# A change to a kernel

A Trainium2 kernel in raw Bass. Each change is traced through the code before it is run; then its result is given, and at the end why.

## The inputs

From the reference program:

~~~python
kernel_name = 'mk_xattn_ffn_d1_seqx_r8_4426e5'
~~~

The reference program's inputs, by name, type and shape:

~~~text
x: float32 [64, 128, 128]
ctx_1024: float32 [64, 120, 128]
mask_BxS2_bf0: bool [64, 120]
L0_xattn_Wq: float32 [128, 128]
L0_xattn_bq: float32 [128]
L0_xattn_Wk: float32 [128, 128]
L0_xattn_bk: float32 [128]
L0_xattn_Wv: float32 [128, 128]
L0_xattn_bv: float32 [128]
L0_xattn_Wo: float32 [128, 128]
L0_xattn_bo: float32 [128]
L0_ffn_Wr: float32 [8, 128]
L0_ffn_W1: float32 [8, 128, 512]
L0_ffn_b1: float32 [8, 512]
L0_ffn_W2: float32 [8, 512, 128]
L0_ffn_b2: float32 [8, 128]
~~~

## The kernel

This version passes the check below. Parts that the changes do not touch are left out, as marked.

~~~python
from contextlib import ExitStack
import concourse.bass as bass
from concourse import mybir
F32 = mybir.dt.float32
F32R = mybir.dt.float32r
U32 = mybir.dt.uint32
I32 = mybir.dt.int32
BF16 = mybir.dt.bfloat16
ALU = mybir.AluOpType
ACT = mybir.ActivationFunctionType
AX = mybir.AxisListType
P = 128
MASKED = -float(2**100)
EPS = 1e-5
class At:
    def __init__(self, pair, parity):
        self.pair, self.parity = pair, parity
# ... lines 18 to 20 left out
    def count(self, each, more=0):
        return self.pair * (2 * each) + (self.parity * each + more)
    def uses(self, each, more=0):
        return self.pair * each + (each + more)
def moe_attention(nc, x, ctx, mask, Wq, bq, Wk, bk, Wv, bv, Wo, bo, Wr, W1, b1, W2, b2, out):
    B, S, D = x.shape
    KL = ctx.shape[1]
    E, _, HID = W1.shape
    H, DH = 16, 8
    G, J = 4, 4
    R = 32
    HI2, MHI, MLO, MSK = 16, 24, 25, 26
    NCH = B // 2
    HC = HID // P
    TB = 512
    NTOK = B * S
    TN = TB // P
    NT = (2 * NTOK + E * (TB - 1)) // TB
    REGION = NTOK + TB
    SPARE = E * REGION
    ROW = D + 4
    NOWHERE = 1 << 20
# ... lines 43 to 48 stand in the diff
        two = lambda name: [sem(f"{name}{k}") for k in range(2)]
        xres = sb("xres", [P, B, D])
        x2s = sb("x2s", [P, N2])
# ... lines 52 to 60 stand in the diff
        qb = [sb(f"qb{k}", [P, 2, G, J, S], F32R) for k in range(2)]
        kb = [sb(f"kb{k}", [P, G, J, K2], F32R) for k in range(2)]
        vs_all = [sb(f"vs{k}", [P, 2, H, R]) for k in range(2)]
        vs = [v[0:KL] for v in vs_all]
        NP = 4
        pt_all = [sb(f"pt{k}", [P, J, S]) for k in range(NP)]
        pt = [p[0:KL] for p in pt_all]
# ... lines 68 to 72 left out
        onT = sb("onT", [P, S])
        wq3 = [sb(f"wq{k}", [P, G, J, R], F32R) for k in ("hi", "lo")]
        wk3 = [sb(f"wk{k}", [P, G, J, R], F32R) for k in ("hi", "lo")]
        wst = ots[1][:].rearrange("p g (j r) -> p g j r", j=J)
        wraw = sb("wraw", [P, 4, D])
        brow = sb("brow", [3, 2, D])
# ... lines 79 to 85 stand in the diff
        keep = sb("keep", [3, 1])
        rowsel = [sb(f"rowsel{k}", [P, 1]) for k in "qk"]
        bvb = sb("bvb", [P, 2, D])
        bob = sb("bob", [P, D])
        ident = sb("ident", [P, P])
        wrT = sb("wrT", [P, E])
        wrraw = sb("wrraw", [E, D])
# ... lines 93 to 104 stand in the diff
        tsum = sb("tsum", [P, 2])
        tinv = sb("tinv", [P, 2])
        tidx = sb("tidx", [P, 2, 8], U32)
# ... lines 108 to 112 left out
        before = sb("before", [P, E], BF16)
# ... lines 114 to 121 left out
        posi = [sb(f"posi{k}", [P, 4], I32) for k in range(2)]
# ... lines 123 to 153 left out
        bank = [st.enter_context(nc.psum_tensor(f"bank{k}", [P, 512], F32)) for k in range(8)]
        wide = bank[0:3]
        scores = bank[3:5]
        heads = bank[5]
        small = bank[6:8]
        w_in, w_in2 = sem("w_in"), sem("w_in2")
        x_in, ctx_in = two("x_in"), two("ctx_in")
        mask_in, mask_f, mask_dram = sem("mask_in"), sem("mask_f"), sem("mask_dram")
        mask_row = two("mask_row")
# ... lines 163 to 169 stand in the diff
        v_full, v_taken = sem("v_full"), sem("v_taken")
        mx_done, nm_full, nm_split = sem("mx_done"), sem("nm_full"), sem("nm_split")
        b_full, exp_done, pv_done = sem("b_full"), sem("exp_done"), sem("pv_done")
        ot_taken, ott_full, rc_done, on_done = sem("ot_taken"), sem("ott_full"), sem("rc_done"), sem("on_done")
        ont_full, ont_taken, wo_full, x1_done = sem("ont_full"), sem("ont_taken"), sem("wo_full"), sem("x1_done")
        x2t_full, x2t_taken, rl_full, rl_taken = sem("x2t_full"), sem("x2t_taken"), sem("rl_full"), sem("rl_taken")
        top_max, top_sub, top_exp, top_chain, routed = (sem(k) for k in ("top_max", "top_sub", "top_exp", "top_chain", "routed"))
        pos_full, pos_taken, pos_chain, pos_done, hot_done, kept = (
            sem(k) for k in ("pos_full", "pos_taken", "pos_chain", "pos_done", "hot_done", "kept"))
        scat, rows2, ids_done = two("scat"), sem("rows2"), sem("ids_done")
        zrow_done, spare_done, b_in = sem("zrow_done"), sem("spare_done"), sem("b_in")
        wraw_in, wsplit, wsave = sem("wraw_in"), sem("wsplit"), sem("wsave")
        cnt_full, tables, tail_done = sem("cnt_full"), sem("tables"), sem("tail_done")
        x_tile, w_tile, y_out = two("x_tile"), two("w_tile"), two("y_out")
        xt_full, xt_hi, xt_lo, id_done = sem("xt_full"), sem("xt_hi"), sem("xt_lo"), sem("id_done")
        h_full, h_hi, h_val, h_lo = sem("h_full"), sem("h_hi"), sem("h_val"), sem("h_lo")
        yt_full, yt_taken, yr_full, yr_taken = sem("yt_full"), sem("yt_taken"), sem("yr_full"), sem("yr_taken")
        y_in, fin_a, fin_b = two("y_in"), sem("fin_a"), sem("fin_b")
        xd = nc.dram_tensor("xd", (SPARE + TB, ROW), F32, kind="Internal").ap()
# ... lines 189 to 191 left out
        out_done = sem("out_done")
# ... lines 193 to 209 left out
        def alone(eng, semaphore, value):
            if not isinstance(value, int):
                value = eng.to_reg(value)
                eng.wait_ge(ident_done, 2)
            eng.wait_ge(semaphore, value)
        def exists(s, back):
            return s is None or 0 <= s + back < NCH
        block = st.enter_context(nc.Block())
        @block.sync
        def _(sp):
# ... lines 220 to 230 left out
            def load(c):
                sp.dma_start(xres[:, bass.ds(c.count(2), 2), :],
                             x[bass.ds(c.count(2), 2), :, :].rearrange("b s d -> s b d")).then_inc(x_in[c.parity], 16)
                sp.dma_start(ctxin[c.parity][:, :, :],
                             ctx[bass.ds(c.count(2), 2), :, :].rearrange("b s d -> s b d")).then_inc(ctx_in[c.parity], 16)
# ... lines 236 to 241 left out
            sp.dma_start(xd[SPARE:SPARE + TB, :].rearrange("(p n) w -> p n w", p=P), zrows[:, :, :]).then_inc(spare_done, 16)
            def slot(s, n):
# ... lines 244 to 250 left out
                if exists(n, 2):
                    c = s + 2
                    if n is None or n >= 0:
# ... lines 254 to 260 stand in the diff
                    load(s + 3)
                if exists(n, 1):
                    c = s + 1
                    for ready, dense, blocks, done in ((2, ks, kb, kblk), (4, qs, qb, qblk)):
                        sp.wait_ge(w_free, c.count(12, ready))
                        if n is not None and n < 1:
                            sp.wait_ge(pool_done, 4)
                        for j in range(J):
                            src, dst = (x[c.parity][R * j:R * j + R] for x in (dense, blocks))
                            if blocks is qb:
                                src, dst = src.rearrange("p b g q -> p (b g) q"), dst.rearrange("p b g j q -> p (b g) j q")
                            sp.dma_start(dst[:, :, j, :].bitcast(F32), src.bitcast(F32)).then_inc(done[c.parity], 16)
                    sp.wait_ge(nm_split, c.count(2, 2))
                    sp.wait_ge(qblk[c.parity], c.uses(64))
# ... lines 275 to 284 left out
            for e in range(E):
                row = sp.value_load(tab_t[0:1, e:e + 1], min_val=0, max_val=SPARE - TB)
                sp.dma_start(xd[bass.ds(row, TB), :].rearrange("(p n) w -> p n w", p=P), zrows[:, :, :]).then_inc(tail_done, 16)
            for k in range(2):
                sp.wait_ge(scat[k], 64 * (NCH // 2))
# ... lines 290 to 332 left out
        def _(pool):
            g = nc.gpsimd
            g.memset(ident[:, :], 0.0).then_inc(ident_done, 1)
# ... lines 336 to 347 left out
            g.memset(zrows[:, :, D:D + 1].bitcast(I32), NOWHERE).then_inc(zrow_done, 1)
            for k in range(2):
                g.memset(rows[k][:, :, :, D:ROW], 0.0).then_inc(kept, 1)
            g.iota(eidx[:, :], [[1, E]], base=0, channel_multiplier=0, allow_small_or_imprecise_dtypes=True).then_inc(kept, 1)
            g.iota(region[:, :], [[REGION, E]], base=0, channel_multiplier=0, allow_small_or_imprecise_dtypes=True).then_inc(kept, 1)
            g.iota(idf[:, :], [[S, 2], [NTOK, 2]], base=0, channel_multiplier=1, allow_small_or_imprecise_dtypes=True).then_inc(kept, 1)
# ... lines 354 to 356 left out
            def slot(s, n):
                if n in WSLOTS:
# ... lines 359 to 361 left out
                        pool.wait_ge(wsave, 16 * e)
                    g.tensor_scalar(wsp[:, 0], hid[:], 1.0, 0.0, ALU.mult, ALU.add).then_inc(wsplit, 1)
                    pool.wait_ge(wsplit, 2 * e + 1)
# ... lines 365 to 378 stand in the diff
                    for b in range(2):
# ... lines 380 to 392 stand in the diff
                    rw = rows[r.parity]
                    g.tensor_scalar(rw[:, :, 1, 0:D], rw[:, :, 0, 0:D], 1.0, 0.0, ALU.mult, ALU.add).then_inc(rows2, 1)
                    g.tensor_scalar(rw[:, :, :, D:D + 1].bitcast(I32).rearrange("p b k a -> p (b k a)"), idf[:, :], 1.0, 0.0, ALU.mult, ALU.add).then_inc(rows2, 1)
# ... lines 396 to 401 stand in the diff
                alone(pool, yr_taken, t.count(1, 1))
                for j in range(TN):
                    g.indirect_dma_start(yd, bass.IndirectOffsetOnAxis(ap=idt[k][:, j:j + 1], axis=0), yrow[k][:, j, :], None,
                                         bounds_check=2 * NTOK - 1, oob_is_err=False).then_inc(y_out[k], 16)
            def tile(t, n):
                k = t.parity
                if n != NT:
                    alone(pool, x_tile[k], t.uses(16))
                    if n is None or n >= 2:
                        alone(pool, y_out[k], t.uses(64, -64))
                    g.tensor_copy(idt[k][:, :], xrow[k][:, :, D:D + 1].bitcast(I32).rearrange("p n a -> p (n a)")).then_inc(id_done, 1)
# ... lines 413 to 418 left out
        def _(dve):
            v = nc.vector
            chain = [0]
            def link(ins):
                chain[0] += 1
                ins.then_inc(dve_chain, 1)
                dve.wait_ge(dve_chain, chain[0])
            def put(ins):
                chain[0] += 1
                ins.then_inc(dve_chain, 1)
            put(v.memset(wst[:], 0.0))
            for k in range(4):
                put(v.memset(bst[k][:], 0.0))
            put(v.memset(mv[:], 1.0))
            put(v.memset(stats[:], 1.0))
# ... lines 434 to 439 stand in the diff
            put(v.memset(bst[0][:, :, :, MSK:MSK + 1], 1.0))
            put(v.memset(bst[1][:, :, :, MHI:MLO + 1], 1.0))
            dve.wait_ge(mask_in, 16)
            v.tensor_copy(maskf[:, :], masku[:, :]).then_inc(mask_f, 1)
            dve.wait_ge(ident_done, 2)
            idv = ident[:, :].rearrange("p (j r) -> p j r", j=J)
            for k, r0 in ((0, 16), (1, 8)):
                put(v.tensor_reduce(rowsel[k][:, :], idv[:, :, r0:r0 + 8], op=ALU.add, axis=AX.XY))
# ... lines 448 to 453 left out
            for k in range(2):
# ... lines 455 to 457 left out
                src = bst[3] if k == 1 else bst[0]
# ... lines 459 to 469 left out
            v.tensor_copy(wrT[:, :], small[0][:, 0:E]).then_inc(prep, 1)
# ... lines 471 to 475 left out
            def normalise(m, first):
                s, k = m
                src = small[0][:, :].rearrange("p (h r) -> p h r", h=H)
                dve.wait_ge(ott_full, s.count(2, k + 1))
                if not first:
                    dve.wait_ge(on_done, s.count(2, k))
                v.reciprocal(rden[:].rearrange("p g j -> p (g j)"), src[:, :, DH]).then_inc(rc_done, 1)
                dve.wait_ge(rc_done, s.count(2, k + 1))
                if not first:
                    dve.wait_ge(ont_full, s.count(2, k))
                v.tensor_tensor(on[:], src[:, :, 0:DH],
                                rden[:].rearrange("p g (j a) -> p (g j) a", a=1).to_broadcast([P, H, DH]),
                                ALU.mult).then_inc(on_done, 1)
            def residual(m):
                s, k = m
                dve.wait_ge(wo_full, s.count(2, k + 1))
                dve.wait_ge(xbo_done, s.count(1, 0 if k < 0 else 1))
                xb = xres[:, bass.ds(s.count(2, k), 1), :].rearrange("p a d -> p (a d)")
                v.tensor_tensor(xb, small[1][:, 0:D], xb, ALU.add).then_inc(x1_done, 1)
# ... lines 495 to 502 stand in the diff
                def unsplit(u):
# ... lines 504 to 530 stand in the diff
                    dve.wait_ge(x_in[f.parity], f.uses(16))
                    todo += [(b, xres[:, bass.ds(f.count(2, b), 1), :]) for b in range(2)]
                if exists(n, -1):
                    dve.wait_ge(x1_done, s.count(2))
                    todo += [(2 + b, xres[:, bass.ds(s.count(2, b - 2), 1), :]) for b in range(2)]
                if todo:
                    if n != -2:
                        dve.wait_ge(ln_done, (s + 2).count(1))
                    for b, src in todo:
                        last = v.bn_stats(stats[:, b, :], src.rearrange("p a d -> p (a d)"))
                    last.then_inc(ln_chain, 1)
                    alone(dve, ln_chain, (s + 2).count(LN, 1))
                    for b, src in todo:
                        last = v.bn_aggr(mv[:, b, :], stats[:, b, :])
                    last.then_inc(ln_chain, 1)
                    dve.wait_ge(ln_chain, (s + 2).count(LN, 2))
                    v.tensor_scalar(ve[:, :], mv[:, :, 1], EPS, None, ALU.add).then_inc(ln_chain, 1)
                def best(u):
                    b, gg = divmod(u, G)
# ... lines 550 to 570 stand in the diff
                        r = s + -1
                        dve.wait_ge(scat[r.parity], r.uses(64, -64))
                        dve.wait_ge(rl_full, s.count(1, -1))
                    for b, src in todo:
                        dst = xn[s.parity][:, b, :] if b < 2 else rows[1 - s.parity][:, b - 2, 0, 0:D]
                        last = v.tensor_scalar(dst, src.rearrange("p a d -> p (a d)"), mv[:, b, 0:1], rstd[:, b:b + 1],
                                               ALU.subtract, ALU.mult)
                    last.then_inc(ln_done, 1)
                if exists(n, -2):
# ... lines 580 to 582 left out
                    v.tensor_tensor(place[:], small[1][:, 16:16 + 2 * E].rearrange("p (b e) -> p b e", b=2),
                                    region[:].rearrange("p (a e) -> p a e", a=1).to_broadcast([P, 2, E]), ALU.add).then_inc(pos_taken, 1)
                    v.tensor_tensor(before[:, :], before[:, :], taken2[:, :], ALU.add).then_inc(pos_chain, 1)
                    dve.wait_ge(pos_taken, r.count(1, 1))
                    for b in range(2):
                        last = v.tensor_tensor(placed[:, 2 * b:2 * b + 2, :], hot[:, b, :, :],
                                               place[:, b:b + 1, :].to_broadcast([P, 2, E]), ALU.mult)
                    last.then_inc(pos_chain, 1)
                    dve.wait_ge(pos_chain, r.count(C, 2))
                    v.tensor_reduce(posf[:, :], placed[:], op=ALU.add, axis=AX.X).then_inc(pos_chain, 1)
                    dve.wait_ge(pos_chain, r.count(C, 3))
                    if exists(n, -4):
# ... lines 595 to 600 stand in the diff
                    normalise((s, 0), n == 0)
                if exists(n, 1):
                    for u in range(4, 8):
                        best(u)
                if exists(n, 0):
                    residual((s, 0))
                if exists(n, -1):
                    alone(dve, rl_full, s.count(1))
# ... lines 609 to 617 left out
                    last.then_inc(rl_taken, 1)
                    v.tensor_tensor(topd[:], top[:], top[:, :, 0:1].to_broadcast([P, 2, E]), ALU.subtract).then_inc(top_sub, 1)
                if exists(n, 1):
                    dve.wait_ge(nm_full, c.count(1, 1))
                    nsrc = small[0][0:J * G * 2, 0:S]
                    v.tensor_scalar(negm[k][:, 0, :], nsrc, -1.0, None, ALU.mult).then_inc(nm_split, 1)
                    dve.wait_ge(nm_split, c.count(2, 1))
                    v.scalar_tensor_tensor(negm[k][:, 1, :], nsrc, -1.0, negm[k][:, 0, :], ALU.mult, ALU.subtract).then_inc(nm_split, 1)
                if exists(n, -1):
                    dve.wait_ge(rl_taken, s.count(1))
                    v.tensor_copy(pick[:, :].rearrange("p (b k) -> p b k", b=2), tidx[:, :, 0:2]).then_inc(top_chain, 1)
                    dve.wait_ge(top_exp, s.count(1))
                    v.tensor_reduce(tsum[:, :], tope[:], op=ALU.add, axis=AX.X).then_inc(top_chain, 1)
# ... lines 631 to 652 left out
            for k, step in enumerate((1, 2, 4)):
                old, new = cum[k], cum[k + 1]
# ... lines 655 to 666 left out
            def lower(t, c):
                dve.wait_ge(h_val, t.count(HC, c + 1))
                v.tensor_tensor(hhl[:, 1, c, :], hid[:, c % 2, :], hhl[:, 0, c, :], ALU.subtract).then_inc(h_lo, 1)
            def lower_x(t):
                dve.wait_ge(xt_hi, t.count(1, 1))
                v.tensor_tensor(xTl[:, :], bank[4][:, :], xTh[:, :], ALU.subtract).then_inc(xt_lo, 1)
            def rows_out(t, first):
                dve.wait_ge(yr_full, t.count(1, 1))
                if not first:
                    dve.wait_ge(y_out[t.parity], t.uses(64, -64))
# ... lines 677 to 688 left out
            def combine(q):
                dve.wait_ge(y_in[q.parity], q.uses(32))
                for i, done in enumerate((fin_a, fin_b)):
                    if i:
                        dve.wait_ge(fin_a, q.count(1, 1))
                    for b in range(TN):
                        xb = xres[:, bass.ds(q.count(TN, b), 1), :].rearrange("p a d -> p (a d)")
                        last = v.scalar_tensor_tensor(xb, yin[i][q.parity][:, b, :],
                                                      prob[:, bass.ds(q.count(TN, b), 1), i:i + 1].rearrange("p a k -> p (a k)"),
                                                      xb, ALU.mult, ALU.add)
                    last.then_inc(done, 1)
            with dve.Fori(0, B // TN // 2) as pair:
                for k in range(2):
                    combine(At(pair, k))
# ... lines 703 to 730 stand in the diff
                            act.wait_ge(pv_done, s.count(8, t - NP + 1))
                        elif n != 0:
# ... lines 733 to 740 stand in the diff
                        act.wait_ge(x2t_full, s.count(1))
                        if n != 1:
                            act.wait_ge(rl_full, s.count(1, -1))
                        a.activation(x2s[:, :], small[0][:, 0:N2], ACT.Copy).then_inc(x2t_taken, 1)
# ... lines 745 to 757 stand in the diff
                act.wait_ge(pv_done, s.count(8, 4 * b + 4))
                if n != 0:
                    act.wait_ge(ott_full, s.count(2, b - 1))
                a.activation(ots[b][:].rearrange("p g q -> p (g q)"), heads[:, :], ACT.Copy).then_inc(ot_taken, 1)
            def take_on(s, k):
                act.wait_ge(ont_full, s.count(2, k + 1))
                if isinstance(s.pair, int) and s.count(2, k) == 0:
                    pass
                else:
                    act.wait_ge(wo_full, s.count(2, k))
                a.activation(onT[:, :], small[1][:, 0:S], ACT.Copy).then_inc(ont_taken, 1)
            slots(act, slot)
            def upper_x(t):
                act.wait_ge(xt_full, t.count(1, 1))
                a.activation(xTh[:, :], bank[4][:, :], ACT.Copy).then_inc(xt_hi, 1)
            def tile(t, n):
# ... lines 774 to 778 left out
                act.wait_ge(w_tile[k], t.uses(32))
# ... lines 780 to 790 left out
                a.activation(yT[:, :], bank[5][:, :], ACT.Identity, bias=btile[k][:, HC:HC + 1]).then_inc(yt_taken, 1)
            tiles(act, tile)
        @block.tensor
        def _(pe):
            t_ = nc.tensor
# ... lines 796 to 798 left out
            t_.transpose(small[0][:, 0:E], wrraw[:, :], ident[0:E, 0:E]).then_inc(wr_T, 1)
            nb = E * (HC + 1)
            t_.transpose(small[0][:, E:E + nb], braw[:, :], ident[0:nb, 0:nb]).then_inc(wr_T, 1)
# ... lines 802 to 809 stand in the diff
                    pe.wait_ge(w_free, 1)
                if u == 0:
                    pe.wait_ge(hl_done, c.count(1, 1))
                    pe.wait_ge(mask_row[k], c.uses(16))
                for gg in range(2):
                    g = 2 * (u % 2) + gg
                    dst = wide[u % 3][:, gg * width:(gg + 1) * width]
                    hi, lo = (w[:, g].rearrange("p j r -> p (j r)") for w in halves)
                    t_.matmul(dst, hi, xcTh[k][:, cols], start=True, stop=False)
                    t_.matmul(dst, hi, xcTl[k][:, cols], start=False, stop=False)
                    t_.matmul(dst, lo, xcTh[k][:, cols], start=False, stop=False)
                    if u < 2:
                        last = t_.matmul(dst, am[0:3, g].rearrange("p j r -> p (j r)"), augx[k][0:3, :], start=False, stop=True)
                    else:
                        last = t_.matmul(dst, am[0:2, g].rearrange("p j r -> p (j r)"), ones2[0:2, :], start=False, stop=True)
                last.then_inc(w_full, 1)
            def values(c, n):
                if n == 0:
                    pe.wait_ge(nm_split, 2)
                elif n != -1:
                    pe.wait_ge(on_done, (c + -1).count(2))
                for b in range(2):
                    last = t_.matmul(small[0][0:KL, b * D:(b + 1) * D],
                                     xcT[c.parity][:, N2 + b * KL:N2 + (b + 1) * KL], wraw[:, 2, :], start=True, stop=True)
                last.then_inc(v_full, 1)
# ... lines 835 to 839 left out
            def turn_on(s, k):
                pe.wait_ge(on_done, s.count(2, k + 1))
                t_.transpose(small[1][:, 0:S], on[:].rearrange("p h d -> p (h d)"), ident[:, :]).then_inc(ont_full, 1)
            def project_out(s, k):
                pe.wait_ge(ont_taken, s.count(2, k + 1))
                t_.matmul(small[1][:, 0:D], onT[:, :], wraw[:, 3, :], start=True, stop=True).then_inc(wo_full, 1)
            def by_query(c, u, n):
                b, g = divmod(u, G)
                if u == 0:
                    pe.wait_ge(kblk[c.parity], c.uses(64))
                pe.wait_ge(w_free, c.count(12, 4 + max(u - 2, 0)))
                t_.matmul(wide[(4 + u) % 3][:, 0:J * KL].rearrange("p (j k) -> p j k", j=J), qs[c.parity][:, b, g, :],
                          kb[c.parity][:, g, :, b * KL:(b + 1) * KL], start=True, stop=True).then_inc(w_full, 1)
            def by_key(s, t, n):
                b, g = divmod(t, G)
                if t == 0:
                    pe.wait_ge(mrow[s.parity], s.uses(128))
# ... lines 857 to 869 left out
            def slot(s, n):
                c = s + 1
                if exists(n, 1):
                    project(c, 0, n)
                if exists(n, -1):
                    if n == NCH:
                        pe.wait_ge(x2t_taken, NCH - 1)
                    else:
                        pe.wait_ge(nm_split, s.count(2, 2))
# ... lines 879 to 904 stand in the diff
                            pe.wait_ge(rl_taken, NCH)
                        pe.wait_ge(top_chain, s.count(6, -6))
                        for b in range(2):
                            dst = small[1][:, 16 + b * E:16 + (b + 1) * E]
                            t_.matmul(dst, tri[:, :], taken[:, b, :], start=True, stop=False)
                            last = t_.matmul(dst, ones[:, :], before[:, :], start=False, stop=b == 0)
# ... lines 911 to 932 stand in the diff
                        pe.wait_ge(on_done, s.count(2, 1 if exists(n, 0) else 0))
                        for b in range(2):
                            last = t_.transpose(small[0][:, b * S:(b + 1) * S], rows[1 - s.parity][:, b, 0, 0:D], ident[:, :])
                        last.then_inc(x2t_full, 1)
                    if exists(n, 0) and t == 6:
                        project_out(s, 0)
                    if exists(n, -1) and t == 7:
                        pe.wait_ge(x2t_taken, s.count(1))
                        pe.wait_ge(x1_done, s.count(2, 1 if exists(n, 0) else 0))
                        for b in range(2):
                            last = t_.matmul(small[1][:, b * E:(b + 1) * E], x2s[:, b * S:(b + 1) * S],
                                             wrT[:, :], start=True, stop=True)
                        last.then_inc(rl_full, 1)
                if exists(n, 1):
                    pe.wait_ge(w_free, c.count(12, 12))
                    if n == -1:
                        pe.wait_ge(v_taken, 1)
                    elif n == 0:
                        pe.wait_ge(on_done, 1)
# ... lines 952 to 972 stand in the diff
            t_.matmul(small[0][:, 0:E], ones[:, :], before[:, :], start=True, stop=True).then_inc(cnt_full, 1)
            def turn_x(t):
                k = t.parity
                pe.wait_ge(x_tile[k], t.uses(16))
# ... lines 977 to 990 left out
            def tile(t, n):
                k = t.parity
                if n == 0:
                    pe.wait_ge(pv_done, 8 * NCH)
                    turn_x(t)
                if n != NT:
                    pe.wait_ge(xt_lo, t.count(1, 1))
                    pe.wait_ge(w_tile[k], t.uses(32))
# ... lines 999 to 1037 left out
~~~

## The check

Each version is built for the chip and then run in the instruction-level simulator with its race detector on. The run must end, and the outputs must be finite and agree with the reference within bounds. A version can fail by a data race, a semaphore race, a deadlock, NaN or inf, wrong values, a read of memory that it has not written, or a refusal by the build. The simulator fills memory that was never written with NaN and refuses most reads of bytes that still belong to an earlier tile.

## Change 1, to the kernel above

~~~diff
--- before.py
+++ after.py
@@ -43,6 +43,7 @@
     SCALE = float(DH) ** -0.5
     N2 = 2 * S
     K2 = 2 * KL
+    KW = 256
     with ExitStack() as st:
         sb = lambda name, shape, dt=F32: st.enter_context(nc.sbuf_tensor(name, shape, dt))
         sem = lambda name: st.enter_context(nc.semaphore(name))
@@ -52,9 +53,9 @@
         ctxin = [sb(f"ctxin{k}", [KL, 2, D]) for k in range(2)]
         xn = [sb(f"xn{k}", [P, 2, D]) for k in range(2)]
         rows = [sb(f"rows{k}", [P, 2, 2, ROW]) for k in range(2)]
-        xcT = [sb(f"xcT{k}", [P, N2 + K2]) for k in range(2)]
-        xcTh = [sb(f"xcTh{k}", [P, N2 + K2], F32R) for k in range(2)]
-        xcTl = [sb(f"xcTl{k}", [P, N2 + K2], F32R) for k in range(2)]
+        xcT = [sb(f"xcT{k}", [P, N2 + KW]) for k in range(2)]
+        xcTh = [sb(f"xcTh{k}", [P, N2 + KW], F32R) for k in range(2)]
+        xcTl = [sb(f"xcTl{k}", [P, N2 + KW], F32R) for k in range(2)]
         part = [sb(f"part{k}", [P, 2 * N2], F32R) for k in range(2)]
         qs = [sb(f"qs{k}", [P, 2, G, S], F32R) for k in range(2)]
         ks = [sb(f"ks{k}", [P, G, K2], F32R) for k in range(2)]
@@ -79,7 +80,7 @@
         bst = [p[0:3].rearrange("p g (j r) -> p g j r", j=J) for p in pt_all]
         augw = part[0][0:3, :].rearrange("p (g j r) -> p g j r", g=G, j=J)
         aug = [sb(f"aug{k}", [3, G, J, R], F32R) for k in "qk"]
-        augx = [sb(f"augx{k}", [3, K2], F32R) for k in range(2)]
+        augx = [sb(f"augx{k}", [3, KW], F32R) for k in range(2)]
         ones2 = sb("ones2", [2, N2], F32R)
         masku = sb("masku", [B, KL], mask.dtype)
         maskf = sb("maskf", [B, KL], F32R)
@@ -93,12 +94,11 @@
         stats = sb("stats", [P, 4, 6])
         mv = sb("mv", [P, 4, 2])
         ve = sb("ve", [P, 4])
-        y0 = sb("y0", [P, 4])
-        y1 = sb("y1", [P, 4])
-        y3 = sb("y3", [P, 4])
-        lnv = sb("lnv", [P, 4])
-        y2 = sb("y2", [P, 4])
-        rstd = sb("rstd", [P, 4])
+        nve = sb("nve", [P, 4])
+        vbits = sb("vbits", [P, 4], I32)
+        ys = [sb(f"y{k}", [P, 4]) for k in range(2)]
+        yy = sb("yy", [P, 4])
+        vyy = sb("vyy", [P, 4])
         top = sb("top", [P, 2, 8])
         topd = sb("topd", [P, 2, 8])
         tope = sb("tope", [P, 2, 8])
@@ -163,7 +163,7 @@
         ident_done, pool_done = sem("ident_done"), sem("pool_done")
         prep = sem("prep")
         wr_T, prep2 = sem("wr_T"), sem("prep2")
-        ln_done, ln_chain, ln_log, ln_act, dve_chain = (sem(k) for k in ("ln_done", "ln_chain", "ln_log", "ln_act", "dve_chain"))
+        ln_done, ln_chain, dve_chain = sem("ln_done"), sem("ln_chain"), sem("dve_chain")
         tx_full, tx_taken, hi_done, hl_done, xbo_done = (sem(k) for k in ("tx_full", "tx_taken", "hi_done", "hl_done", "xbo_done"))
         w_full, w_part, w_free = sem("w_full"), sem("w_part"), sem("w_free")
         qblk, kblk, mrow = two("qblk"), two("kblk"), two("mrow")
@@ -254,7 +254,7 @@
                         sp.wait_ge(w_full, s.count(12, 4))
                     if n is not None and n < 0:
                         sp.wait_ge(prep, 1)
-                    sp.dma_start(augx[c.parity][2:3, :].bitcast(F32).rearrange("a (b k) -> a b k", b=2),
+                    sp.dma_start(augx[c.parity][2:3, 0:K2].bitcast(F32).rearrange("a (b k) -> a b k", b=2),
                                  maskd.bitcast(F32)[bass.ds(c.count(2), 2), :].rearrange("(a b) k -> a b k", a=1)).then_inc(mask_row[c.parity], 16)
                 if exists(n, 3) and n != -2:
                     sp.wait_ge(tx_full, s.count(1, 2))
@@ -365,14 +365,6 @@
                     g.tensor_tensor(wsp[:, 1], hid[:], wsp[:, 0], ALU.subtract).then_inc(wsplit, 1)
                 if exists(n, 2):
                     c = s + 2
-                    k = c.parity
-                    pool.wait_ge(tx_taken, c.count(1, 1))
-                    if n is None or n >= 0:
-                        alone(pool, w_full, s.count(12, 4))
-                    g.tensor_scalar(xcTh[k][:, :], xcT[k][:, :], 1.0, 0.0, ALU.mult, ALU.add).then_inc(hi_done, 1)
-                    alone(pool, hi_done, c.count(1, 1))
-                    g.tensor_tensor(xcTl[k][:, :], xcT[k][:, :], xcTh[k][:, :], ALU.subtract).then_inc(hl_done, 1)
-                if exists(n, 2):
                     if n == -2:
                         pool.wait_ge(w_in2, 48)
                     alone(pool, ln_done, c.count(1, 1))
@@ -380,13 +372,6 @@
                         xb = xres[:, bass.ds(c.count(2, b), 1), :]
                         last = g.tensor_tensor(xb, xb, bob[:, :].rearrange("p (a d) -> p a d", a=1), ALU.add)
                     last.then_inc(xbo_done, 1)
-                if exists(n, -2):
-                    r = s + -2
-                    alone(pool, pos_done, r.count(1, 1))
-                    for bk in range(4):
-                        g.indirect_dma_start(xd, bass.IndirectOffsetOnAxis(ap=posi[r.parity][:, bk:bk + 1], axis=0),
-                                             rows[r.parity][:, bk // 2, bk % 2, :], None,
-                                             bounds_check=SPARE - 1, oob_is_err=False).then_inc(scat[r.parity], 16)
                 if exists(n, -1):
                     r = s + -1
                     alone(pool, ln_done, r.count(1, 4))
@@ -396,6 +381,21 @@
                     alone(pool, rows2, r.count(3, 2))
                     g.tensor_scalar(idf[:, :], idf[:, :], 1.0, float(N2), ALU.mult, ALU.add).then_inc(rows2, 1)
                     alone(pool, rows2, r.count(3, 3))
+                if exists(n, 2):
+                    k = c.parity
+                    pool.wait_ge(tx_taken, c.count(1, 1))
+                    if n is None or n >= 0:
+                        alone(pool, w_full, s.count(12, 4))
+                    g.tensor_scalar(xcTh[k][:, :], xcT[k][:, :], 1.0, 0.0, ALU.mult, ALU.add).then_inc(hi_done, 1)
+                    alone(pool, hi_done, c.count(1, 1))
+                    g.tensor_tensor(xcTl[k][:, :], xcT[k][:, :], xcTh[k][:, :], ALU.subtract).then_inc(hl_done, 1)
+                if exists(n, -2):
+                    r = s + -2
+                    alone(pool, pos_done, r.count(1, 1))
+                    for bk in range(4):
+                        g.indirect_dma_start(xd, bass.IndirectOffsetOnAxis(ap=posi[r.parity][:, bk:bk + 1], axis=0),
+                                             rows[r.parity][:, bk // 2, bk % 2, :], None,
+                                             bounds_check=SPARE - 1, oob_is_err=False).then_inc(scat[r.parity], 16)
             slots(pool, slot)
             def scatter(t):
                 k = t.parity
@@ -434,6 +434,7 @@
             put(v.memset(ones2[:].bitcast(F32), 1.0))
             for k in range(2):
                 put(v.memset(augx[k][:].bitcast(F32), 1.0))
+                put(v.memset(xcT[k][:, N2 + K2:N2 + KW], 0.0))
                 link(v.memset(vs[k][:], 0.0))
                 put(v.memset(vs[k][:, :, :, DH:DH + 1], 1.0))
             put(v.memset(bst[2][:, :, :, MSK:MSK + 1], MASKED))
@@ -495,8 +496,7 @@
             def slot(s, n):
                 c = s + 1
                 k = c.parity
-                LN = 7
-                lnbase = (s + 2).count(LN)
+                LN = 14
                 if exists(n, 1) and (n is None or n >= 1):
                     dve.wait_ge(b_full, s.count(8))
                     dve.wait_ge(pv_done, s.count(8))
@@ -504,27 +504,25 @@
                     dve.wait_ge(w_part, c.count(4, u + 1))
                     gs = slice(2 * (u % 2), 2 * (u % 2) + 2)
                     if u < 2:
-                        views = ks[k][:, gs, :], wide[u % 3][:, 0:2 * K2], part[u % 2][:, 0:2 * K2]
-                        views = (views[0], *(w.rearrange("p (g n) -> p g n", g=2) for w in views[1:]))
+                        views = ks[k][:, gs, :], *(w[:, 0:2 * KW].rearrange("p (g n) -> p g n", g=2)[:, :, 0:K2]
+                                                   for w in (wide[u % 3], part[u % 2]))
                     else:
                         views = qs[k][:, :, gs, :], *(w[:, 0:2 * N2].rearrange("p (g b q) -> p b g q", g=2, b=2)
                                                       for w in (wide[u % 3], part[u % 2]))
                     v.tensor_tensor(*views, ALU.subtract).then_inc(w_free, 1)
-                if exists(n, 1):
-                    unsplit(0)
-                    unsplit(1)
-                if exists(n, -1):
-                    normalise((s, -1), False)
-                if exists(n, 1):
-                    unsplit(2)
-                    unsplit(3)
-                if exists(n, -1):
-                    residual((s, -1))
-                if exists(n, 1):
+                def add_values():
                     dve.wait_ge(v_full, c.count(1, 1))
                     v.tensor_tensor(vs[k][:, :, :, 0:DH].rearrange("p b h d -> p (b h) d"),
                                     small[0][0:KL, 0:2 * D].rearrange("p (b h d) -> p (b h) d", b=2, h=H),
                                     bvb[0:KL].rearrange("p b (h d) -> p (b h) d", h=H), ALU.add).then_inc(v_taken, 1)
+                if exists(n, 1):
+                    unsplit(0)
+                if exists(n, -1):
+                    normalise((s, -1), False)
+                if exists(n, 1):
+                    unsplit(1)
+                if exists(n, -1):
+                    residual((s, -1))
                 todo = []
                 if exists(n, 2):
                     f = s + 2
@@ -550,21 +548,40 @@
                     dve.wait_ge(w_full, c.count(12, 5 + u))
                     v.tensor_reduce(mx[:, :, b, gg], wide[(4 + u) % 3][:, 0:J * KL].rearrange("p (j k) -> p j k", j=J),
                                     op=ALU.max, axis=AX.X).then_inc(w_free, 1)
-                if exists(n, 1):
-                    if n is None or n >= 0:
-                        dve.wait_ge(nm_full, c.count(1))
-                    best(0)
-                    best(1)
+                def newton(k):
+                    if not todo:
+                        return
+                    dve.wait_ge(ln_chain, (s + 2).count(LN, 3 + k))
+                    if k == 0:
+                        v.tensor_scalar(nve[:, :], ve[:, :], -0.5, None, ALU.mult)
+                        last = v.tensor_scalar(vbits[:, :], ve[:, :].bitcast(I32), 1, None, ALU.logical_shift_right)
+                    elif k == 1:
+                        last = v.tensor_scalar(ys[0][:, :].bitcast(I32), vbits[:, :], -1.0, float(0x5F3759DF), ALU.mult, ALU.add)
+                    elif k % 3 == 2:
+                        last = v.tensor_tensor(yy[:, :], ys[(k - 2) // 3 % 2][:, :], ys[(k - 2) // 3 % 2][:, :], ALU.mult)
+                    elif k % 3 == 0:
+                        last = v.tensor_tensor(vyy[:, :], yy[:, :], nve[:, :], ALU.mult)
+                    else:
+                        old, new = (k - 4) // 3 % 2, 1 - (k - 4) // 3 % 2
+                        last = v.scalar_tensor_tensor(ys[new][:, :], vyy[:, :], 1.5, ys[old][:, :], ALU.add, ALU.mult)
+                    last.then_inc(ln_chain, 1)
+                rstd = ys[1]
+                newton(0)
+                if exists(n, 1):
+                    unsplit(2)
+                newton(1)
+                newton(2)
+                newton(3)
+                if exists(n, 1):
+                    unsplit(3)
+                newton(4)
+                newton(5)
+                if exists(n, 1):
+                    add_values()
+                for step in range(6, 11):
+                    newton(step)
                 if todo:
-                    dve.wait_ge(ln_act, (s + 2).count(1, 1))
-                    v.tensor_tensor(y1[:, :], y0[:, :], y0[:, :], ALU.mult).then_inc(ln_chain, 1)
-                    dve.wait_ge(ln_chain, (s + 2).count(LN, 4))
-                    v.tensor_tensor(y2[:, :], y1[:, :], ve[:, :], ALU.mult).then_inc(ln_chain, 1)
-                    dve.wait_ge(ln_chain, (s + 2).count(LN, 5))
-                    v.tensor_scalar(y3[:, :], y2[:, :], -0.5, 1.5, ALU.mult, ALU.add).then_inc(ln_chain, 1)
-                    dve.wait_ge(ln_chain, (s + 2).count(LN, 6))
-                    v.tensor_tensor(rstd[:, :], y3[:, :], y0[:, :], ALU.mult).then_inc(ln_chain, 1)
-                    dve.wait_ge(ln_chain, (s + 2).count(LN, 7))
+                    dve.wait_ge(ln_chain, (s + 2).count(LN, 14))
                     if exists(n, 2) and (n is None or n >= 0):
                         dve.wait_ge(tx_full, s.count(1, 1))
                     if exists(n, -3):
@@ -595,6 +612,10 @@
                         dve.wait_ge(scat[r.parity], r.uses(64, -64))
                     v.tensor_copy(posi[r.parity][:, :], posf[:, :]).then_inc(pos_done, 1)
                 if exists(n, 1):
+                    if n is None or n >= 0:
+                        dve.wait_ge(nm_full, c.count(1))
+                    best(0)
+                    best(1)
                     best(2)
                     best(3)
                 if exists(n, 0):
@@ -703,28 +724,21 @@
         @block.scalar
         def _(act):
             a = nc.scalar
+            def halve(c, u, n):
+                if n == -1 and u == 0:
+                    act.wait_ge(prep, 1)
+                act.wait_ge(w_full, c.count(12, u + 1))
+                if u >= 2:
+                    act.wait_ge(w_free, c.count(12, u - 1))
+                width, used = ((KW, K2), (N2, N2))[u // 2]
+                dst, src = (w[:, 0:2 * width].rearrange("p (g n) -> p g n", g=2)[:, :, 0:used] for w in (part[u % 2], wide[u % 3]))
+                a.activation(dst, src, ACT.Identity, scale=rowsel[1 - u // 2][:, 0:1]).then_inc(w_part, 1)
             def slot(s, n):
                 c = s + 1
                 if exists(n, 1):
-                    for u in range(4):
-                        width = (K2, N2)[u // 2]
-                        if n == -1 and u == 0:
-                            act.wait_ge(prep, 1)
-                        act.wait_ge(w_full, c.count(12, u + 1))
-                        if u >= 2:
-                            act.wait_ge(w_free, c.count(12, u - 1))
-                        a.activation(part[u % 2][:, 0:2 * width], wide[u % 3][:, 0:2 * width],
-                                     ACT.Identity, scale=rowsel[1 - u // 2][:, 0:1]).then_inc(w_part, 1)
-                        if u == 2 and exists(n, -1):
-                            take_on(s, -1)
-                elif exists(n, -1):
-                    take_on(s, -1)
+                    halve(c, 0, n)
+                    halve(c, 1, n)
                 for t in range(8):
-                    if t == 3 and n != NCH + 1:
-                        act.wait_ge(ln_chain, (s + 2).count(7, 3))
-                        a.activation(lnv[:, :], ve[:, :], ACT.Ln).then_inc(ln_log, 1)
-                        act.wait_ge(ln_log, (s + 2).count(1, 1))
-                        a.activation(y0[:, :], lnv[:, :], ACT.Exp, scale=-0.5).then_inc(ln_act, 1)
                     if exists(n, 0):
                         act.wait_ge(b_full, s.count(8, t + 1))
                         if t >= NP:
@@ -733,8 +747,19 @@
                             act.wait_ge(pv_done, s.count(8, t - NP + 1))
                         a.activation(pt[t % NP][:].rearrange("p j q -> p (j q)"), scores[t % 2][0:KL, :], ACT.Exp,
                                      scale=SCALE).then_inc(exp_done, 1)
+                    if t == 0 and exists(n, -1):
+                        take_on(s, -1)
+                    if t in (1, 2) and exists(n, 1):
+                        halve(c, t + 1, n)
                     if t == 4 and exists(n, 0):
                         take_heads(s, 0, n)
+                    if t == 5 and exists(n, 2):
+                        f = s + 2
+                        act.wait_ge(tx_full, f.count(1, 1))
+                        if n is None or n >= 0:
+                            act.wait_ge(hl_done, s.count(1, 1))
+                            act.wait_ge(v_full, s.count(1, 1))
+                        a.activation(xcT[f.parity][:, 0:N2 + K2], small[1][:, 0:N2 + K2], ACT.Copy).then_inc(tx_taken, 1)
                     if t == 6 and exists(n, 0):
                         take_on(s, 0)
                     if t == 6 and exists(n, -1):
@@ -745,13 +770,6 @@
                 if exists(n, -1):
                     act.wait_ge(top_sub, s.count(1))
                     a.activation(tope[:].rearrange("p b e -> p (b e)"), topd[:].rearrange("p b e -> p (b e)"), ACT.Exp).then_inc(top_exp, 1)
-                if exists(n, 2):
-                    f = s + 2
-                    act.wait_ge(tx_full, f.count(1, 1))
-                    if n is None or n >= 0:
-                        act.wait_ge(hl_done, s.count(1, 1))
-                        act.wait_ge(v_full, s.count(1, 1))
-                    a.activation(xcT[f.parity][:, :], small[1][:, 0:N2 + K2], ACT.Copy).then_inc(tx_taken, 1)
                 if exists(n, 0):
                     take_heads(s, 1, n)
             def take_heads(s, b, n):
@@ -802,8 +820,8 @@
             pe.wait_ge(prep, 1)
             def project(c, u, n):
                 k = c.parity
-                halves, cols, am = (((wk3, slice(N2, N2 + K2), aug[1]), (wq3, slice(0, N2), aug[0]))[u // 2])
-                width = (K2, N2)[u // 2]
+                halves, cols, am = (((wk3, slice(N2, N2 + KW), aug[1]), (wq3, slice(0, N2), aug[0]))[u // 2])
+                width = (KW, N2)[u // 2]
                 if n != -1:
                     pe.wait_ge(w_free, c.count(12, u - 2))
                 elif u == 3:
@@ -879,26 +897,24 @@
                     turn_heads(s, -1)
                 if exists(n, 1):
                     project(c, 1, n)
-                    project(c, 2, n)
-                if exists(n, -1):
-                    if n is not None and n >= NCH - 1:
-                        pe.wait_ge(rl_taken, n - 1)
-                    else:
-                        pe.wait_ge(tx_taken, s.count(1, 2))
-                    turn_on(s, -1)
-                if exists(n, 1):
-                    project(c, 3, n)
-                    values(c, n)
-                if exists(n, -1):
-                    project_out(s, -1)
                 if exists(n, 0):
                     by_key(s, 0, n)
                     by_key(s, 1, n)
+                if exists(n, -1):
+                    if exists(n, -2):
+                        pe.wait_ge(rl_taken, s.count(1, -1))
+                    turn_on(s, -1)
                 for t in range(8):
                     if exists(n, 0):
                         weigh(s, t, n)
                         if t < 6:
                             by_key(s, t + 2, n)
+                    if exists(n, -1) and t == 0:
+                        project_out(s, -1)
+                    if exists(n, 1) and t in (0, 1):
+                        project(c, t + 2, n)
+                        if t == 1:
+                            values(c, n)
                     if exists(n, -2) and t == 2:
                         pe.wait_ge(x1_done, s.count(2, 0) if exists(n, -1) else 2 * NCH)
                         if n == NCH + 1:
@@ -911,22 +927,35 @@
                             if b:
                                 last = t_.matmul(dst, ones[:, :], taken[:, 0, :], start=False, stop=True)
                         last.then_inc(pos_full, 1)
-                    if exists(n, 1) and 2 <= t < 6:
-                        by_query(c, 2 * t - 4, n)
-                        by_query(c, 2 * t - 3, n)
+                    if exists(n, 1) and 3 <= t < 7:
+                        by_query(c, 2 * t - 6, n)
+                        by_query(c, 2 * t - 5, n)
                     if exists(n, 0) and t == 4:
                         if exists(n, 1):
                             pe.wait_ge(v_taken, c.count(1, 1))
                         else:
                             pe.wait_ge(on_done, s.count(2))
                         turn_heads(s, 0)
-                    if exists(n, -2) and t == 5:
-                        pe.wait_ge(pos_taken, s.count(1, -1))
+                    if exists(n, 2) and t == 4:
+                        f = s + 2
+                        pe.wait_ge(ln_done, f.count(1, 1))
+                        pe.wait_ge(ctx_in[f.parity], f.uses(16))
+                        if exists(n, -2):
+                            pe.wait_ge(pos_taken, s.count(1, -1))
+                        elif n == 1:
+                            pe.wait_ge(x1_done, 2)
+                        elif n != -2:
+                            pe.wait_ge(tx_taken, n + 2)
+                        for b in range(2):
+                            t_.transpose(small[1][:, b * S:(b + 1) * S], xn[f.parity][:, b, :], ident[:, :])
+                        for b in range(2):
+                            last = t_.transpose(small[1][:, N2 + b * KL:N2 + (b + 1) * KL], ctxin[f.parity][:, b, :], ident[0:KL, 0:KL])
+                        last.then_inc(tx_full, 1)
                     if exists(n, 0) and t == 5:
-                        if n == 0:
-                            pe.wait_ge(tx_taken, 2)
+                        if exists(n, 2):
+                            pe.wait_ge(tx_taken, s.count(1, 3))
                         else:
-                            pe.wait_ge(x1_done, s.count(2))
+                            pe.wait_ge(pos_taken, s.count(1, -1))
                         turn_on(s, 0)
                     if exists(n, -1) and t == 6:
                         pe.wait_ge(ln_done, s.count(1, 3))
@@ -952,21 +981,6 @@
                     else:
                         pe.wait_ge(x2t_taken, s.count(1))
                     t_.transpose(small[0][0:J * G * 2, 0:S], mx[:].rearrange("p j b g -> p (j b g)"), ident[:, :]).then_inc(nm_full, 1)
-                if exists(n, 2):
-                    f = s + 2
-                    pe.wait_ge(ln_done, f.count(1, 1))
-                    pe.wait_ge(ctx_in[f.parity], f.uses(16))
-                    if n == -1:
-                        pe.wait_ge(tx_taken, 1)
-                    elif n == 0:
-                        pe.wait_ge(x1_done, 1)
-                    elif n != -2:
-                        pe.wait_ge(rl_taken, s.count(1))
-                    for b in range(2):
-                        t_.transpose(small[1][:, b * S:(b + 1) * S], xn[f.parity][:, b, :], ident[:, :])
-                    for b in range(2):
-                        last = t_.transpose(small[1][:, N2 + b * KL:N2 + (b + 1) * KL], ctxin[f.parity][:, b, :], ident[0:KL, 0:KL])
-                    last.then_inc(tx_full, 1)
             slots(pe, slot)
             pe.wait_ge(pos_chain, 3 * NCH)
             pe.wait_ge(x2t_taken, NCH)
~~~

### Trace

1. Hunks in order.
- KW = 256 is added. xcT, xcTh, xcTl and augx widen to KW; the mask DMA targets `augx[..][2:3, 0:K2]`.
- The y0..rstd tiles become nve, vbits, ys, yy, vyy. ln_log and ln_act go.
- Pool: the xcTh/xcTl split and the scatter move after the rows block.
- DVE: pad memset; LN 7 to 14; unsplit, normalise, residual and add_values reordered; Newton rsqrt; best(0), best(1) moved after the positions.
- ACT: `halve` spread over t; Ln/Exp removed; take_on(s,-1) at t=0; xcT copy at t=5.
- PE: KW columns in projections u<2; by_key 0,1 earlier; project 2,3 and values in t=0,1; by_query at t=3..6; tx transposes at t=4; the t=5 pos_taken wait replaced; wait before turn_on(s,-1) rewritten.

2. Is the pad written before it is read? `put(v.memset(xcT[k][:, N2 + K2:N2 + KW], 0.0))` is early on DVE. Pool reads whole xcT after tx_taken, which follows tx_full, which follows ln_done from DVE after those memsets. augx is memset over all KW columns and PE waits prep. The xcT copy writes only 0:N2+K2, so the pad stays zero.

3. Width: 2*KW = 512 fp32, one 2 KiB bank, and part holds 2*N2 = 512. The views take `[:, :, 0:K2]` of each half on both ACT and DVE, matching PE's `gg * width`. Consistent.

4. Newton arithmetic. k=0 shifts the bits; k=1 computes magic minus vbits in fp32 (about 5e8, rounded to a few tens of units, harmless in a seed); k=2,3,4 give ys[1]; 5,6,7 give ys[0]; 8,9,10 give ys[1]. `rstd = ys[1]` is right. Formula: (y*y*(-0.5v) + 1.5)*y. Three iterations from about 2e-3 reach fp32 accuracy. Counts: stats 1, aggr 2, ve 3, eleven steps to 14; newton(k) waits 3+k and the end waits 14. nve has no increment, but the next DVE instruction does, and DVE is strict FIFO. ys[1] of the previous slot was read before ln_done, which is waited on before bn_stats. Logical shift on int32 is raw-bit mode and exact. Correct.

5. Deadlock in a middle slot s, c=s+1? PE: project 0, turn_heads, project 1, by_key 0,1, turn_on, then t=0 weigh 0, by_key 2, project_out, project 2. ACT: halve 0,1, exp0, take_on, exp1, halve 2, exp2, halve 3, exp3, exp4, take_heads, exp5, xcT copy. take_on needs ont_full 2s, issued before t=0; project_out needs ont_taken after exp0, whose by_key was issued. DVE residual then unsplit 2 gets its w_part from halve 2. by_query 0 at t=3 needs w_free 12c+4 (unsplit 3). by_query 3 at t=4 waits 12c+5, best(0), which follows the layer norm and positions; pos_full was issued at t=2. tx at t=4 needs ln_done and pos_taken, both ahead of best. ACT reaches its copy after exp5 (by_key 5 at t=3).

6. Later: by_query 7 at t=6 waits w_free 12c+9, best(4), after normalise(s,0). That needs ott_full 2s+1 (t=4) and best(0..3), whose queries were issued by t=4. turn_on(s,0) at t=5 waits tx_taken s+3, matching f=s+2. No cycle there.

7. Prologue. n=-2: tx has no small[1] predecessor wait; the removed code had none either, and the prep lines are left out. n=-1: tx_taken 1; n=0: tx_taken 2; n=1: x1_done 2, from residual(1,-1). Does n=1's turn_on lose protection from residual(0,0)'s read of small[1]? `pe.wait_ge(on_done, ...)` waits 2, from normalise(1,-1), later on DVE's FIFO than residual(0,0). Ordered.

8. Pool: xbo waits ln_done s+3, the rows block the same value, the split tx_taken s+3, the scatter pos_done s-1. DVE's write of rows waits for the scatter of chunk s-3, issued in pool slot s-1. No cycle.

9. Now the removed wait:
`if exists(n, -2) and t == 5: pe.wait_ge(pos_taken, s.count(1, -1))`.
It ran whenever exists(n,-2), n=NCH and NCH+1 included. Its replacements sit under exists(n,2) (t=4) and, inside exists(n,0), the else of exists(n,2) (t=5). At n=NCH both conditions are false, since NCH is not below NCH. So in slot NCH PE has no pos_taken wait. What touches small[1] there afterwards?

10. n=NCH, t=2: position matmuls write small[1][:, 16:16+2E], pos_full. t=7: the router matmuls write `small[1][:, b * E:(b + 1) * E]` with start=True. PE waits between: t=6 ln_done NCH+3 and on_done 2*NCH; t=7 x2t_taken NCH and x1_done 2*NCH. DVE order in that slot: normalise, residual, layer norm, `last.then_inc(ln_done, 1)`, and only then `v.tensor_tensor(place[:], small[1][:, 16:16 + 2 * E]...).then_inc(pos_taken, 1)`. Every DVE signal PE waits for is raised before the place read. x2t_taken comes from ACT, whose copy waits on x2t_full and rl_full, not on pos_taken. So nothing orders the DVE read before the PE write of the same bank, same quadrants.

11. Do the columns overlap? Positions begin at 16 and the router fills 0:2E, so presumably not. The Trainium skill's PSUM page says a TensorE write and a VectorE read of one bank and quadrant collide even at disjoint columns, and that guarding must be by bank. The kernel acts on this: for n == NCH+1 it waits `rl_taken, NCH` before writing columns from 16 up, although the router result lies below. Left-out lines 580 to 582 are on DVE and cannot make PE wait.

12. Slot NCH+1 also lost the wait, but the next small[] write there is the count matmul into small[0] after pos_chain 3*NCH. Harmless. Slots NCH-2 and NCH-1 keep pos_taken through turn_on(s,0).

13. Weighing: numbers, counts and progress hold. The fault is the missing pos_taken in slot NCH, an unordered PE write and DVE read in bank small[1]. In time the DVE read probably finishes first, so values would agree; a detector that works from ordering by bank would report it. The doubt is whether it compares banks or bytes. The forecast is a race report on small[1] in slot NCH.

Verdict before the run: it fails with a data race (chance of passing: 27 in 100).

### Result

The version failed with a data race.

~~~text
PsumBankConflict: PSUM bank conflict (core 0): PE WRITE(bank7) and the earlier DVE READ(bank7) both use PSUM bank 7, partitions 0-31, and nothing orders them: the earlier instruction is DVE instruction #2147 and engine PE is only synchronized with DVE instructions through #2146.
Prior Instruction I-3213 : DVE TensorTensor wait:S[pos_full]>=31 out=[dt.float32@place_set:[[16, 128], [1, 16]]] in=[dt.float32@bank7_set+16:[[512, 128], [1, 16]], dt.float32@region_set:[[8, 128], [0, 2], [1, 8]]] op=AluOpType.add  update:S[pos_taken]++1
Current Instruction I-6220 :  PE Matmult wait:S[x1_done]>=64 out=[dt.float32@bank7_set:[[512, 128], [1, 8]]] in=[dt.float32@wrT_set:[[8, 128], [1, 8]], dt.float32@x2s_set:[[256, 128], [1, 128]]] start_tensor_calc=True stop_tensor_calc=True tile_size=(128, 128) tile_position=(0, 0) 
~~~

## Trying a fix

Step 10 found it: with `NCH` = 32, slot 32's `place` read, which follows `pos_full` 31, and the router matmul at `x1_done` 64 share bank 7. DVE #2147 is that read; PE is synchronized only through #2146. The router matmul needs `pos_taken` 31.

~~~diff
--- before.py
+++ after.py
@@ -968,4 +968,6 @@
                     if exists(n, -1) and t == 7:
                         pe.wait_ge(x2t_taken, s.count(1))
+                        if n == NCH:
+                            pe.wait_ge(pos_taken, NCH - 1)
                         pe.wait_ge(x1_done, s.count(2, 1 if exists(n, 0) else 0))
                         for b in range(2):
~~~

The wait orders the `place` read before the router matmul. It cannot close a cycle by the printed lines: `pos_full` 31 is issued at t=2, and DVE reaches `place` before it needs this slot's `rl_full`. Earlier slots keep `pos_taken`, and slot 33 has no router matmul. The tail and the final values were not reached, so a numerical fault or another race there remains the main risk. Chance of passing: 88 in 100.

The patched version passed the check.

The run confirms that ordering the router matmul after the `place` read in slot 32 clears the report, and that slot 33, the tail and the output values hold in the simulator; the patched version was not run on a chip. It is a cure. It gives up only the overlap of those two accesses in that slot, and the whole change stays. By the printed lines, the removed t = 5 wait, kept for n == NCH, would also do; that was not run. The argument against a cycle passes over lines 580 to 582, left out just before the `place` read; the message shows that read's wait for `pos_full`, and the patched run ended.

## Why change 1 failed

With E = 8 the two accesses touch different columns, 0 to 15 and 16 to 31. The deciding rule, from the PSUM page of the Trainium skill, goes by bank and partition quadrant, not by bytes. Before the change, `if exists(n, -2) and t == 5:` made PE wait for `pos_taken` in the draining slots too. By the same page a chip would be harmed if the two accesses overlapped in time; that was not run.

The trace in hindsight. The forecast before the first run was right. Steps 9 and 10 decided it, and they hold.

Step 4 is false in "Three iterations from about 2e-3": the 0x5F3759DF seed is off by up to about 3.4e-2, and about 2e-3 is reached after the first iteration. Three iterations still suffice for fp32, so its conclusion stands, and the passing run of the patched version agrees. Its "about 5e8" is the size of `vbits` for a variance near 1; the difference from the magic number is about 1e9. The rounding is still tens of units and harmless in a seed.

Step 11's "presumably not" on overlapping columns is settled by the widths in the message, which give E = 8. Step 13's doubt, banks or bytes, is settled: the checker compares bank and partitions. Step 7 left the prologue's prep lines unseen; the patched version passed with them in place.

To carry over. When a wait that guards a PSUM bank moves under new slot conditions, evaluate those conditions in the draining slots, and check that every later access there by another engine to the same bank and partition quadrant, even to other columns, is ordered after the access that the wait guarded.
